# A change to a kernel

A Trainium2 kernel in raw Bass. Each change is traced through the code before it is run; then its result is given, and at the end why.

## The inputs

The reference program's inputs, by name, type and shape:

~~~text
x: float32 [6250, 512]
src: int32 [100000]
dst: int32 [100000]
L0_gnn_W1: float32 [512, 512]
L0_gnn_b1: float32 [512]
L0_gnn_W2: float32 [512, 512]
L0_gnn_b2: float32 [512]
L0_mix_qkv_weight: float32 [1536, 512]
L0_mix_proj_weight: float32 [512, 512]
L0_mix_proj_bias: float32 [512]
L0_ffn_attn_w: float32 [512, 1]
L0_ffn_attn_b: float32 [1]
L0_ffn_gate_w: float32 [512, 8]
L0_ffn_gate_b: float32 [8]
L0_ffn_w1: float32 [8, 512, 256]
L0_ffn_b1: float32 [8, 256]
L0_ffn_w2: float32 [8, 256, 512]
L0_ffn_b2: float32 [8, 512]
~~~

## The kernel

This version passes the check below. Parts that the changes do not touch are left out, as marked.

~~~python
from contextlib import ExitStack
import numpy as np
import concourse.bass as bass
from concourse import mybir
F32, F16, I32, U32 = mybir.dt.float32, mybir.dt.float16, mybir.dt.int32, mybir.dt.uint32
ALU = mybir.AluOpType
ACT = mybir.ActivationFunctionType
AX = mybir.AxisListType
RMAX = bass.bass_isa.ReduceOp.max
P = 128
N, D, E = 6250, 512, 100000
HEAD = 32
NE, H = 8, 256
C = D // P
HC = H // P
T = (N + P - 1) // P
TAIL = N - (T - 1) * P
ROWS = T * P
BLOCKS = (E + P - 1) // P
R = 16
COLS = (BLOCKS + 2 + R - 1) // R * R
ROUNDS = COLS // R
U = 4
RG = R // U
OG = 8
GROUPS = COLS // U
CH = (BLOCKS + P - 1) // P
FULL = BLOCKS // P
XN = 5
XI = 3
G4 = 4
NG = T // G4
EPS_LN = 1e-5
EPS_ATT = 1e-15
EPS_GATE = 1e-9
SX = 2.0 ** 10
SW = 2.0 ** 14
SK = 2.0 ** -19
SP_ = 2.0 ** 14
LOW = -1e30
FAR = 1 << 20
K_, Q_, W_, M_, W1_, HB_, W2_ = range(7)
def real(t):
    return not isinstance(t, int) or 0 <= t < T
def after(eng, sem, count):
    if not isinstance(count, int) or count > 0:
        eng.wait_ge(sem, count)
def pipeline(eng, body, first, lo, hi, last):
    for i in range(first, lo):
        body(i)
    with eng.Fori(lo, hi) as i:
        body(i)
    for i in range(hi, last):
        body(i)
def program(nc, x, src, dst, gw1, gb1, gw2, gb2, qkv_w, proj_w, proj_b, attn_w, attn_b, gate_w, gate_b,
            w1, b1, w2, b2, out):
    ctx = ExitStack()
    with ctx:
        def sb(name, shape, dt):
            return ctx.enter_context(nc.sbuf_tensor(name, shape, dt))
        table = nc.dram_tensor("table", (N, 2 * D), F16, kind="Internal").ap()
        x2_dram = nc.dram_tensor("x2_rows", (ROWS, D), F32, kind="Internal").ap()
        xT = sb("xT", [P, 2 * C, ROWS], F16)
# ... lines 64 to 66 left out
        raw_src = flat[:, o:o + CH * P].bitcast(I32).rearrange("p (a f) -> p a f", a=CH)
        o += CH * P
        raw_dst = flat[:, o:o + CH * P].bitcast(I32).rearrange("p (a f) -> p a f", a=CH)
        o += CH * P
        f_src = flat[:, o:o + CH * P].rearrange("p (a f) -> p a f", a=CH)
        o += CH * P
        f_dst = flat[:, o:o + CH * P].rearrange("p (a f) -> p a f", a=CH)
# ... lines 74 to 78 left out
        wk, wq, wg1, wg2 = (wts[:, k] for k in range(4))
# ... lines 80 to 86 left out
        xnhl = ring[:, 0:XN, :]
        xin = ring32[:, XN:XN + XI, :]
        xn32 = ring32[:, XN + XI:XN + XI + 2, :]
        k32 = ring32[:, XN + XI + 2, :]
# ... lines 91 to 100 left out
        wvT, m32, pT32 = work[:, 0:4], work[:, 0:4], work[:, 4:8]
# ... lines 102 to 116 left out
        ones = sb("ones", [P, P], F32)
# ... lines 118 to 128 left out
        before = sb("before", [P, CH], I32)
# ... lines 130 to 132 left out
        rowi = sb("rowi", [P, 1], F32)
        rowmask = sb("rowmask", [P, 1], F32)
        rowlow = sb("rowlow", [P, 1], F32)
# ... lines 136 to 143 left out
        st6 = sb("st6", [P, 6], F32)
        mv = sb("mv", [P, 2], F32)
        std = sb("std", [P, 1], F32)
        rs0 = sb("rs0", [P, 1], F32)
        rstd = sb("rstd", [P, 1], F32)
# ... lines 149 to 168 left out
        top = sb("top", [P, 8], F32)
        topi = sb("topi", [P, 8], U32)
        gexp = sb("gexp", [P, 2], F32)
        b1t = sb("b1t", [P, 2, HC], F32)
        bank = [ctx.enter_context(nc.psum_tensor(f"bank{k}", [P, D], F32)) for k in range(8)]
        ps_q, ps_o, ps_b, ps_agg, ps_deg, ps_ta, ps_tp, ps_tx = bank
        ps_t = [bank[b][:, :].bitcast(F16).rearrange("p (q n) -> p q n", q=2 * C)[:, 0:C, :] for b in (4, 6)]
        ps_k = bank[5]
        names = """consts pads_made ident_made dve_chain act_chain pool_chain
            edges_loaded biases_loaded small_loaded floats_made turned_edges below_made below_summed
            firsts_made cols_made
            amax_made gmax_made scales_made w_turned w_hi_made w_lo_made
            x_loaded stats_made mv_made std_made rs_made rstd_made xn_made hi_made lo_made table_stored
            t_made t_hi_taken t_lo_taken k_made k32_made khi_made klo_made kacc_made g_made
            ksum_made gt_hi_copied gt_lo_copied vt_made vtm_made m_made m32_made mmax_made mgmax_made mscale_made
            mhi_made mlo_made p2_ready
            arrived released iota_made oh_made oh_used q_made w_made den_made den2_made rec_made p_made turned_ah turned_p
            turned_x2 agg_made dg_made rd_made ah_made ahT_hi ahT_lo pT_hi pT_lo lin_made xa_made x2_made x2_stored
            st2_made mv2_made std2_made rs2_made rstd2_made xn2_made sraw_made sc_made negm_made exp_made
# ... lines 188 to 191 left out
        s = {n: ctx.enter_context(nc.semaphore(n)) for n in names}
        w_loaded = [ctx.enter_context(nc.semaphore(f"w_loaded{k}")) for k in range(6)]
        e_loaded = [ctx.enter_context(nc.semaphore(f"e_loaded{k}")) for k in range(4)]
        slot_loaded = [ctx.enter_context(nc.semaphore(f"slot_loaded{k}")) for k in range(R)]
        block = ctx.enter_context(nc.Block())
        NCONST = 14
        SPLIT = 4 * C
        def cols(t, w=P):
            return bass.ds(t * P, w)
        def one(a, k):
            return a[:, bass.ds(k, 1), :].rearrange("p a f -> p (a f)")
        def bcast(v, n):
            return v.rearrange("(a n) -> a n", a=1).to_broadcast([P, n])
        @block.sync
        def _(sp):
            def weight(k, w):
                sp.dma_start(raw_w[k], w.rearrange("(a p) f -> p a f", p=P)).then_inc(w_loaded[k], 16)
            weight(0, qkv_w[D:2 * D])
            sp.wait_ge(s["pads_made"], 1)
            for raw, dr in ((raw_dst, dst), (raw_src, src)):
                sp.dma_start(raw[:, 0:FULL, :],
                             dr[0:FULL * P * P].rearrange("(k p e) -> p k e", p=P, e=P)).then_inc(s["edges_loaded"], 16)
                o, last = FULL * P * P, BLOCKS - FULL * P - 1
                sp.dma_start(raw[0:last, FULL, :],
                             dr[o:o + last * P].rearrange("(p e) -> p e", e=P)).then_inc(s["edges_loaded"], 16)
                o += last * P
                sp.dma_start(raw[last:last + 1, FULL, 0:E - o],
                             dr[o:E].rearrange("(p e) -> p e", p=1)).then_inc(s["edges_loaded"], 16)
            with nc.allow_non_contiguous_dma(reason="an edge in 128, 3 KB in all"):
                ends = dst[0:(BLOCKS - 1) * P].rearrange("(r e) -> r e", e=P)[:, P - 1:P]
                sp.dma_start(before[1:P, 0:1], ends[0:P - 1, :]).then_inc(s["edges_loaded"], 16)
                sp.dma_start(before[:, 1:FULL], ends[P - 1:FULL * P - 1, :].rearrange("(k p) e -> p (k e)", p=P)
                             ).then_inc(s["edges_loaded"], 16)
                sp.dma_start(before[0:BLOCKS - FULL * P, FULL:FULL + 1], ends[FULL * P - 1:BLOCKS - 1, :]
                             ).then_inc(s["edges_loaded"], 16)
            for k, w in enumerate((qkv_w[0:D], gw1, gw2, qkv_w[2 * D:3 * D], proj_w)):
                weight(k + 1, w)
            def rows(i):
                if real(i):
                    after(sp, s["xn_made"], i - XI + 1)
                    sp.sem_inc(s["turn"], 1)
                    after(sp, s["x_loaded"], 16 * i)
                    n = TAIL if isinstance(i, int) and i == T - 1 else P
                    sp.dma_start(xin[0:n, bass.ds(i % XI, 1), :].rearrange("p a f -> p (a f)"),
                                 x[bass.ds(i * P, n), :]).then_inc(s["x_loaded"], 16)
                t = i - 5
                if real(t):
                    n = TAIL if isinstance(t, int) and t == T - 1 else P
                    after(sp, s["hi_made"], t + 1)
                    after(sp, s["lo_made"], t + 1)
                    after(sp, s["table_stored"], 16 * t)
                    sp.dma_start(table[bass.ds(t * P, n), :],
                                 xnhl[0:n, bass.ds(t % XN, 1), :].rearrange("p a f -> p (a f)")
                                 ).then_inc(s["table_stored"], 16)
            pipeline(sp, rows, 0, 6, T - 1, T + 5)
            sp.wait_ge(s["firsts_made"], 1)
            passes = sp.value_load(first_i[0:1, T + 1:T + 2], min_val=1, max_val=T)
            with sp.Fori(0, passes) as a:
                with sp.Fori(0, ROUNDS) as g:
                    for k in range(R):
                        sp.wait_ge(slot_loaded[k], (a * ROUNDS + g) * 16 + 16)
                        if k % U == U - 1:
                            sp.sem_inc(s["arrived"], 1)
            sp.wait_ge(s["chosen"], 1)
            for e in range(2):
# ... lines 257 to 265 left out
            def group(g):
                whole = not isinstance(g, int) or g < NG
                j = G4 if whole else 1
                after(sp, s["out_stored"], 16 * (g - 1))
                sp.sem_inc(s["turn"], 1)
                after(sp, s["x2g_loaded"], 16 * g)
                sp.dma_start(x2g[:, bass.ds(g % 2, 1), 0:j, :].rearrange("p a j f -> p (a j) f"),
                             x2_dram[bass.ds(g * G4 * P, j * P), :].rearrange("(j p) f -> p j f", p=P)
                             ).then_inc(s["x2g_loaded"], 16)
            def store(g):
                after(sp, s["y_made"], G4 * g + G4)
                sp.dma_start(out[bass.ds(g * G4 * P, G4 * P), :].rearrange("(j p) f -> p j f", p=P),
                             x2g[:, bass.ds(g % 2, 1), :, :].rearrange("p a j f -> p (a j) f")
                             ).then_inc(s["out_stored"], 16)
# ... lines 280 to 294 left out
        def _(pool):
            made = [0]
            def link(ins):
                made[0] += 1
                ins.then_inc(s["pool_chain"], 1)
                pool.wait_ge(s["pool_chain"], made[0])
            imp = dict(allow_small_or_imprecise_dtypes=True)
            link(pool.memset(raw_dst[:, FULL, :], FAR))
            link(pool.memset(raw_src[:, FULL, :], 0))
            link(pool.memset(before[:], 0))
            pool.sem_inc(s["pads_made"], 1)
            link(pool.memset(ident[:], 0.0))
            link(pool.affine_select(out=ident[:], in_=ident[:], compare_op=ALU.not_equal, fill=1.0, base=0,
                                    pattern=[[-1, P]], channel_multiplier=1))
            pool.sem_inc(s["ident_made"], 1)
            pool.memset(amax[:], 0.0).then_inc(s["consts"], 1)
            pool.iota(tile_base[:], pattern=[[P, T + 1]], base=0, channel_multiplier=0, **imp).then_inc(s["consts"], 1)
            link(pool.tensor_copy(ident16[:], ident[:]))
            link(pool.memset(hmask[:], 1.0))
            hm = hmask[:, :].rearrange("p (a c) -> p a c", c=HEAD)
            link(pool.affine_select(out=hm, in_=hm, compare_op=ALU.is_ge, fill=0.0, base=0,
                                    pattern=[[-HEAD, P // HEAD], [0, HEAD]], channel_multiplier=1))
            link(pool.affine_select(out=hm, in_=hm, compare_op=ALU.is_ge, fill=0.0, base=HEAD - 1,
                                    pattern=[[HEAD, P // HEAD], [0, HEAD]], channel_multiplier=-1))
            pool.memset(ones[:], 1.0).then_inc(s["consts"], 1)
            pool.memset(zero16[:], 0.0).then_inc(s["consts"], 1)
            pool.memset(ones16[:], 1.0).then_inc(s["consts"], 1)
            pool.memset(epsc[:], EPS_LN / (SX * SX)).then_inc(s["consts"], 1)
            pool.memset(kacc, 0.0).then_inc(s["consts"], 1)
            pool.iota(iota16[:], pattern=[[1, P]], base=0, channel_multiplier=0, **imp).then_inc(s["consts"], 1)
            pool.iota(uns[:], pattern=[[COLS, T + 1]], base=0, channel_multiplier=0, **imp).then_inc(s["consts"], 1)
            pool.iota(rowi[:], pattern=[[0, 1]], base=0, channel_multiplier=1, **imp).then_inc(s["consts"], 1)
            pool.memset(src_col[:], 0).then_inc(s["consts"], 1)
            pool.memset(dst_col[:], -1.0).then_inc(s["consts"], 1)
            pool.memset(sm[:, :], LOW).then_inc(s["consts"], 1)
            pool.memset(lsum[:], 0.0).then_inc(s["consts"], 1)
            for k in range(3):
                pool.wait_ge(s["amax_made"], k + 1)
                pool.partition_all_reduce(gmax[:, k:k + 1], amax[:, k:k + 1], P, RMAX).then_inc(s["gmax_made"], 1)
            def keys(i):
                if real(i):
                    pool.wait_ge(s["khi_made"], i + 1)
                    pool.tensor_tensor(out=one(khl, i % 2)[:, D:2 * D], in0=k32, in1=one(khl, i % 2)[:, 0:D],
                                       op=ALU.subtract).then_inc(s["klo_made"], 1)
                    after(pool, s["kacc_made"], i)
                    pool.tensor_tensor(out=kacc, in0=kacc, in1=k32, op=ALU.add).then_inc(s["kacc_made"], 1)
            pipeline(pool, keys, 0, 1, T, T)
            pool.wait_ge(s["mmax_made"], 1)
            pool.partition_all_reduce(gmax[:, 3:4], amax[:, 3:4], P, RMAX).then_inc(s["mgmax_made"], 1)
            pool.wait_ge(s["firsts_made"], 1)
            pool.wait_ge(s["cols_made"], 4)
            pool.wait_ge(s["table_stored"], 16 * T)
# ... lines 347 to 356 left out
                        pool.sem_inc(s["turn"], 1)
# ... lines 358 to 368 left out
        def _(pe):
            mm = nc.tensor.matmul
            def three(out_, wh, wl, mh, ml, n, first=True, last=True):
                for c in range(n):
                    mm(out_, wh(c), mh(c), start=first and c == 0, stop=False)
                    mm(out_, wh(c), ml(c), start=False, stop=False)
                for c in range(n):
                    r = mm(out_, wl(c), mh(c), start=False, stop=last and c == n - 1)
                return r
            def turn_weight(k):
                pe.wait_ge(w_loaded[k], 16)
                for c in range(C):
                    n = k * C + c
                    after(pe, s["w_hi_made"], n - 3)
                    after(pe, s["w_lo_made"], min(n - 3, SPLIT))
                    for a in range(C):
                        r = nc.tensor.transpose(bank[n % 4][:, a * P:(a + 1) * P],
                                                raw_w[k][:, a, c * P:(c + 1) * P], ident[:])
                    r.then_inc(s["w_turned"], 1)
            pe.wait_ge(s["ident_made"], 1)
            turn_weight(0)
            pe.wait_ge(s["floats_made"], 2)
            for j, f in enumerate((f_dst, f_src)):
                for k in range(CH):
                    r = nc.tensor.transpose(bank[4 + 2 * j + k // C][:, k % C * P:(k % C + 1) * P], f[:, k, :], ident[:])
                    if k == C - 1 or k == CH - 1:
                        r.then_inc(s["turned_edges"], 1)
            turn_weight(1)
            pe.wait_ge(s["consts"], NCONST)
            pe.wait_ge(s["below_made"], 1)
            pe.wait_ge(s["cols_made"], 1)
            for k in range(CH):
                mm(bank[4][:, 0:T + 1], ones16[:], below[:, k, :], start=(k == 0), stop=(k == CH - 1))
            mm(bank[4][:, T + 1:T + 2], ones16[:], back16[:], start=True, stop=True).then_inc(s["below_summed"], 1)
            for k in range(2, 6):
                turn_weight(k)
            pe.wait_ge(s["w_hi_made"], 6 * C)
            pe.wait_ge(s["w_lo_made"], SPLIT)
            def keys(i):
                t = i + 1
                if real(t):
                    after(pe, s["lo_made"], t + 1)
                    after(pe, s["t_hi_taken"], t)
                    after(pe, s["t_lo_taken"], t)
                    for q in range(2 * C):
                        r = nc.tensor.transpose(ps_t[q // C][:, q % C, :], one(xnhl, t % XN)[:, q * P:(q + 1) * P], ident16[:])
                    r.then_inc(s["t_made"], 1)
                t = i
                if real(t):
                    after(pe, s["t_hi_taken"], t + 1)
                    after(pe, s["t_lo_taken"], t + 1)
                    after(pe, s["k32_made"], t)
                    three(ps_k[:, :], lambda c: xT[:, c, cols(t)], lambda c: xT[:, C + c, cols(t)],
                          lambda c: wk[:, 0, c, :], lambda c: wk[:, 1, c, :], C).then_inc(s["k_made"], 1)
                t = i - 1
                if real(t):
                    pe.wait_ge(s["klo_made"], t + 1)
                    kh, kl, xs = one(khl, t % 2)[:, 0:D], one(khl, t % 2)[:, D:2 * D], one(xnhl, t % XN)
                    st, en = (isinstance(t, int) and t == 0), (isinstance(t, int) and t == T - 1)
                    for c in range(C):
                        mm(bank[c][:, :], xs[:, c * P:(c + 1) * P], kh, start=st, stop=False)
                        mm(bank[c][:, :], xs[:, c * P:(c + 1) * P], kl, start=False, stop=False)
                        r = mm(bank[c][:, :], xs[:, D + c * P:D + (c + 1) * P], kh, start=False, stop=en)
                    r.then_inc(s["g_made"], 1)
# ... lines 433 to 445 left out
            for j in range(C):
                mm(bank[j][:, :], vtm[:, j, :], pT32[:, j, :], start=True, stop=True).then_inc(s["m_made"], 1)
            pe.sem_inc(s["released"], RG)
            pe.sem_inc(s["oh_used"], OG)
# ... lines 450 to 455 left out
                def half(k0, last=False):
                    for k in range(k0, k0 + U // 2):
                        mm(ps_agg[:, :], w[:, k, :], rows[:, k, 0:D], start=False, stop=False, skip_group_check=True)
                        r = mm(ps_agg[:, :], w[:, k, :], rows[:, k, D:2 * D], start=False,
                               stop=last and k == k0 + U // 2 - 1, skip_group_check=True)
                        d = mm(ps_deg[:, 0:1], w[:, k, :], ones16[:, 0:1], start=False, stop=False, skip_group_check=True)
                    return r, d
# ... lines 463 to 550 left out
            def hidden(g, n):
                for b in range(2 * HC):
                    e, hc = b // HC, b % HC
                    after(pe, s["g32_made"], 2 * HC * g - 2 * HC + b + 1)
                    three(bank[b][:, 0:n], lambda c: w1s[:, 0, e, c, hc * P:(hc + 1) * P],
                          lambda c: w1s[:, 1, e, c, hc * P:(hc + 1) * P],
                          lambda c: xT[:, c, bass.ds(g * G4 * P, n)],
                          lambda c: xT[:, C + c, bass.ds(g * G4 * P, n)], C).then_inc(s["z_made"], 1)
            def outs(g, tiles):
                after(pe, s["h_lo"], 2 * HC * g + 2 * HC)
                for j in range(tiles):
                    for e in range(2):
                        after(pe, s["pre_made"], 2 * (G4 * g + j) - 4 + e + 1)
                        hh = hT[:, bass.ds(g % 2, 1)].rearrange("p b a e c n -> p (b a) e c n")
                        three(bank[4 + 2 * (j % 2) + e][:, :],
                              lambda c: hh[:, 0, e, c, j * P:(j + 1) * P], lambda c: hh[:, 1, e, c, j * P:(j + 1) * P],
                              lambda c: w2s[:, 0, e, c, :], lambda c: w2s[:, 1, e, c, :], HC).then_inc(s["eo_made"], 1)
# ... lines 568 to 577 left out
        def _(act):
            F = nc.scalar.activation
            made = [0]
            def link(ins):
                made[0] += 1
                ins.then_inc(s["act_chain"], 1)
                act.wait_ge(s["act_chain"], made[0])
            act.dma_start(biasb[:], bcast(gb1, D)).then_inc(s["biases_loaded"], 16)
            act.dma_start(bias2[:, 0], bcast(gb2, D)).then_inc(s["biases_loaded"], 16)
            act.dma_start(bias3[:, 0], bcast(proj_b, D)).then_inc(s["biases_loaded"], 16)
            act.dma_start(awb[:], attn_w.rearrange("(a n) b -> a (n b)", a=1).to_broadcast([P, D])
                          ).then_inc(s["small_loaded"], 16)
            act.dma_start(abb[:], bcast(attn_b, 1)).then_inc(s["small_loaded"], 16)
            act.dma_start(gbb[:], bcast(gate_b, NE)).then_inc(s["small_loaded"], 16)
            act.dma_start(gwt[:], gate_w.rearrange("(c p) e -> p c e", p=P)).then_inc(s["small_loaded"], 16)
            act.wait_ge(s["edges_loaded"], 144)
            F(f_dst, raw_dst, ACT.Copy).then_inc(s["floats_made"], 1)
            F(f_src, raw_src, ACT.Copy).then_inc(s["floats_made"], 1)
            def split_weight(k, out_, scales, col):
                after(act, s["scales_made"], scales)
                for c in range(C):
                    n = k * C + c
                    act.wait_ge(s["w_turned"], n + 1)
                    if col is None:
                        F(out_[:, c, :], bank[n % 4][:, :], ACT.Copy).then_inc(s["w_hi_made"], 1)
                    else:
                        F(out_[:, 0, c, :], bank[n % 4][:, :], ACT.Copy, scale=scale[:, col:col + 1]
                          ).then_inc(s["w_hi_made"], 1)
            split_weight(0, wk, 1, K_)
            act.wait_ge(s["consts"], NCONST)
            for j, col in enumerate((dst_col, src_col)):
                for h in range(2):
                    w = min(C * P, BLOCKS - h * C * P)
                    act.wait_ge(s["turned_edges"], 2 * j + h + 1)
                    F(col[:, 1 + h * C * P:1 + h * C * P + w], bank[4 + 2 * j + h][:, 0:w], ACT.Copy
                      ).then_inc(s["cols_made"], 1)
            split_weight(1, wq, 2, Q_)
            split_weight(2, wg1, 3, W_)
            split_weight(3, wg2, 3, W_)
            split_weight(4, wvT, 0, None)
            split_weight(5, pT32, 0, None)
            def keys(i):
                t = i + 1
                if real(t):
                    after(act, s["t_made"], t + 1)
                    F(xT[:, 0:C, cols(t)], ps_t[0], ACT.Copy).then_inc(s["t_hi_taken"], 1)
                t = i + 3
                if real(t):
                    after(act, s["xn_made"], t + 1)
                    after(act, s["g_made"], t - XN + 1)
                    after(act, s["table_stored"], 16 * (t - XN + 1))
                    F(one(xnhl, t % XN)[:, 0:D], one(xn32, t % 2), ACT.Copy).then_inc(s["hi_made"], 1)
                t = i + 4
                if real(t):
                    after(act, s["mv_made"], t + 1)
                    after(act, s["rs_made"], t)
                    F(std[:], mv[:, 1:2], ACT.Sqrt, bias=epsc[:], scale=1.0 / (SX * SX)).then_inc(s["std_made"], 1)
                t = i
                if real(t):
                    after(act, s["k32_made"], t + 1)
                    after(act, s["g_made"], t - 1)
                    F(one(khl, t % 2)[:, 0:D], k32, ACT.Copy).then_inc(s["khi_made"], 1)
            pipeline(act, keys, -4, 2, T - 4, T)
            act.wait_ge(s["g_made"], T)
            for c in range(2):
                F(gt32[:, c, :], bank[c][:, :], ACT.Copy).then_inc(s["gt_hi_copied"], 1)
            act.wait_ge(s["mscale_made"], 1)
            for c in range(C):
                r = F(wm[:, 0, c, :], m32[:, c, :], ACT.Copy, scale=scale[:, M_:M_ + 1])
            r.then_inc(s["mhi_made"], 1)
            def layer(i):
                t = i - 3
                if real(t):
                    after(act, s["turned_x2"], t + 1)
                    F(xT[:, 0:C, cols(t)], ps_tx[:, :].rearrange("p (c n) -> p c n", c=C), ACT.Copy).then_inc(s["x2T_hi"], 1)
                t = i - 2
                if real(t):
# ... lines 655 to 658 left out
                if real(t):
                    after(act, s["turned_ah"], t + 1)
                    F(ahT[:, 0], ps_ta[:, :].rearrange("p (c n) -> p c n", c=C), ACT.Copy).then_inc(s["ahT_hi"], 1)
                    after(act, s["turned_p"], t + 1)
                    F(pT[:, 0], ps_tp[:, :].rearrange("p (c n) -> p c n", c=C), ACT.Copy, scale=SP_).then_inc(s["pT_hi"], 1)
                t = i - 2
                if real(t):
# ... lines 666 to 668 left out
                    after(act, s["acc_made"], t)
                    F(accs, acc, ACT.Copy, scale=e2[:, 0:1]).then_inc(s["accs_made"], 1)
                    after(act, s["x2_stored"], 16 * t)
                    after(act, s["x2_made"], t + 1)
                    act.dma_start(x2_dram[bass.ds(t * P, P), :], x2).then_inc(s["x2_stored"], 16)
                t = i
                if real(t):
# ... lines 676 to 681 left out
                    after(act, s["rd_made"], t + 1)
                    F(ah32, ps_agg[:, :], ACT.Copy, scale=rd[:]).then_inc(s["ah_made"], 1)
            pipeline(act, layer, 0, 4, T - 1, T + 3)
            act.wait_ge(s["best_made"], 2)
# ... lines 686 to 688 left out
            act.wait_ge(s["e_scales"], 1)
            F(w1s[:, 0], w1raw, ACT.Copy, scale=scale[:, W1_:W1_ + 1]).then_inc(s["w1_hi"], 1)
            F(w2s[:, 0], w2raw, ACT.Copy, scale=scale[:, W2_:W2_ + 1]).then_inc(s["w2_hi"], 1)
            act.wait_ge(s["b_loaded"], 64)
            def hidden(g, n):
                for b in range(2 * HC):
                    e, hc = b // HC, b % HC
                    after(act, s["z_made"], 2 * HC * g + b + 1)
                    after(act, s["h_lo"], 2 * HC * g - 2 * HC + b + 1)
                    F(g32[:, b, 0:n], bank[b][:, 0:n], ACT.Gelu, bias=b1t[:, e, hc:hc + 1], scale=mix[:, 3:4]
                      ).then_inc(s["g32_made"], 1)
                    after(act, s["g32_made"], 2 * HC * g + b + 1)
                    after(act, s["eo_made"], 2 * G4 * g - 2 * G4)
                    hh = hT[:, bass.ds(g % 2, 1)].rearrange("p b a e c n -> p (b a) e c n")
                    F(hh[:, 0, e, hc, 0:n], g32[:, b, 0:n], ACT.Copy, scale=scale[:, HB_:HB_ + 1]).then_inc(s["h_hi"], 1)
            def outs(g, tiles):
                for j in range(tiles):
                    for e in range(2):
                        m = 2 * (G4 * g + j) + e
                        after(act, s["pre_made"], m + 1)
                        after(act, s["y_half"], m - 3)
                        F(act2[:, j % 2, e], pre[:, j % 2, e], ACT.Gelu).then_inc(s["act_made"], 1)
# ... lines 711 to 720 left out
        def _(dve):
            V = nc.vector
            made = [0]
            def link(ins):
                made[0] += 1
                ins.then_inc(s["dve_chain"], 1)
                dve.wait_ge(s["dve_chain"], made[0])
            def powers(a, b, sw=SW):
                link(V.tensor_scalar(gmax[:, a:b], gmax[:, a:b], 1e-30, None, ALU.max))
                link(V.tensor_scalar(pow2[:, a:b].bitcast(I32), gmax[:, a:b].bitcast(I32), 0x7F800000, None,
                                     ALU.bitwise_and))
                link(V.reciprocal(scale[:, a:b], pow2[:, a:b]))
                link(V.tensor_scalar(scale[:, a:b], scale[:, a:b], sw, None, ALU.mult))
                link(V.tensor_scalar(undo[:, a:b], pow2[:, a:b], 1.0 / sw, None, ALU.mult))
            def largest(k, col):
                dve.wait_ge(w_loaded[k], 16)
                link(V.tensor_reduce(amax[:, col:col + 1], raw_w[k], AX.XY, ALU.max, apply_absolute_value=True))
            def lo_part(k, w, col):
                for c in range(C):
                    n = k * C + c
                    dve.wait_ge(s["w_hi_made"], n + 1)
                    V.scalar_tensor_tensor(out=w[:, 1, c, :], in0=bank[n % 4][:, :], scalar=scale[:, col:col + 1],
                                           in1=w[:, 0, c, :], op0=ALU.mult, op1=ALU.subtract).then_inc(s["w_lo_made"], 1)
            dve.wait_ge(s["ident_made"], 1)
            dve.wait_ge(s["consts"], 2)
            largest(0, K_)
            dve.sem_inc(s["amax_made"], 1)
            dve.wait_ge(s["edges_loaded"], 144)
            V.tensor_tensor(below, raw_dst[:, :, P - 1:P].to_broadcast([P, CH, T + 1]),
                            tile_base[:, None, :].to_broadcast([P, CH, T + 1]), ALU.is_lt)
            V.tensor_tensor(steps[:, :, 0:1], raw_dst[:, :, 0:1], before[:, :, None], ALU.subtract)
            link(V.tensor_tensor(steps[:, :, 1:P], raw_dst[:, :, 1:P], raw_dst[:, :, 0:P - 1], ALU.subtract))
            link(V.tensor_reduce(least[:, 0:1], steps, AX.XY, ALU.min))
            link(V.tensor_scalar(back16[:], least[:, 0:1], 0.0, None, ALU.is_lt))
            dve.sem_inc(s["below_made"], 1)
            dve.wait_ge(s["gmax_made"], 1)
            powers(K_, K_ + 1)
            dve.sem_inc(s["scales_made"], 1)
            lo_part(0, wk, K_)
            largest(1, Q_)
            dve.sem_inc(s["amax_made"], 1)
            largest(2, W_)
            largest(3, 7)
            link(V.tensor_tensor(amax[:, W_:W_ + 1], amax[:, W_:W_ + 1], amax[:, 7:8], ALU.max))
            dve.sem_inc(s["amax_made"], 1)
            dve.wait_ge(s["gmax_made"], 2)
            powers(Q_, Q_ + 1)
            dve.sem_inc(s["scales_made"], 1)
            lo_part(1, wq, Q_)
            dve.wait_ge(s["gmax_made"], 3)
            powers(W_, W_ + 1)
            dve.sem_inc(s["scales_made"], 1)
            lo_part(2, wg1, W_)
            lo_part(3, wg2, W_)
            dve.wait_ge(s["consts"], NCONST)
            dve.wait_ge(s["below_summed"], 1)
            link(V.tensor_copy(firsts[:], bank[4][:, 0:T + 1]))
            link(V.tensor_scalar(firsts[:, 1:T + 1], firsts[:, 1:T + 1], 1.0, None, ALU.add))
            link(V.tensor_scalar(unsorted[:], bank[4][:, T + 1:T + 2], 0.0, None, ALU.is_gt))
            link(V.tensor_scalar(uns[:], uns[:], float(COLS * T - 1), None, ALU.min))
            link(V.tensor_tensor(uns[:], uns[:], firsts[:], ALU.subtract))
            link(V.scalar_tensor_tensor(out=first_i[:, 0:T + 1], in0=uns[:], scalar=unsorted[:], in1=firsts[:],
                                        op0=ALU.mult, op1=ALU.add))
            link(V.tensor_scalar(upper[:], first_i[:, 0:T + 1], U.bit_length() - 2, 1, ALU.arith_shift_right,
                                 ALU.bitwise_and))
            link(V.tensor_scalar(lower[:], upper[:], 1, None, ALU.bitwise_xor))
            link(V.tensor_scalar(first_i[:, 0:T + 1], first_i[:, 0:T + 1], U.bit_length() - 1, None,
                                 ALU.arith_shift_right))
            link(V.tensor_scalar(first_i[:, T + 1:T + 2], unsorted[:], float(T - 1), 1.0, ALU.mult, ALU.add))
            dve.sem_inc(s["firsts_made"], 1)
            link(V.tensor_scalar(rowmask[:], rowi[:], float(TAIL), None, ALU.is_lt))
            link(V.tensor_scalar(rowlow[:], rowmask[:], -LOW, LOW, ALU.mult, ALU.add))
            dve.wait_ge(s["biases_loaded"], 48)
            link(V.tensor_tensor(bias2[:, 0], bias2[:, 0], bias3[:, 0], ALU.add))
            link(V.tensor_tensor(biasb[:], biasb[:], bias2[:, 0], ALU.add))
            def keys(i):
                t = i + 1
                if real(t):
                    after(dve, s["t_made"], t + 1)
                    V.tensor_copy(xT[:, C:2 * C, cols(t)], ps_t[1]).then_inc(s["t_lo_taken"], 1)
                t = i + 3
                if real(t):
                    after(dve, s["std_made"], t + 1)
                    V.reciprocal(rs0[:], std[:]).then_inc(s["rs_made"], 1)
                    after(dve, s["rs_made"], t + 1)
                    m = rowmask[:] if isinstance(t, int) and t == T - 1 else ones[:, 0:1]
                    V.tensor_scalar(rstd[:], rs0[:], m, None, ALU.mult).then_inc(s["rstd_made"], 1)
                    after(dve, s["rstd_made"], t + 1)
                    after(dve, s["hi_made"], t - 1)
                    V.tensor_scalar(one(xn32, t % 2), one(xin, t % XI), mv[:, 0:1], rstd[:],
                                    ALU.subtract, ALU.mult).then_inc(s["xn_made"], 1)
                t = i + 2
                if real(t):
                    after(dve, s["hi_made"], t + 1)
                    V.tensor_tensor(one(xnhl, t % XN)[:, D:2 * D], one(xn32, t % 2), one(xnhl, t % XN)[:, 0:D],
                                    ALU.subtract).then_inc(s["lo_made"], 1)
                t = i + 4
                if real(t):
                    after(dve, s["x_loaded"], 16 * t + 16)
                    V.bn_stats(st6[:], one(xin, t % XI)).then_inc(s["stats_made"], 1)
                    after(dve, s["stats_made"], t + 1)
                    after(dve, s["xn_made"], t)
                    dve.sem_inc(s["turn"], 1)
                    V.bn_aggr(mv[:], st6[:]).then_inc(s["mv_made"], 1)
                t = i
                if real(t):
                    after(dve, s["k_made"], t + 1)
                    after(dve, s["kacc_made"], t)
                    V.tensor_scalar(k32, ps_k[:, :], SK, 0.0, ALU.mult, ALU.max).then_inc(s["k32_made"], 1)
            pipeline(dve, keys, -4, 2, T - 4, T)
            dve.wait_ge(s["g_made"], T)
            for c in (2, 3):
                V.tensor_copy(gt32[:, c, :], bank[c][:, :]).then_inc(s["gt_lo_copied"], 1)
            dve.wait_ge(s["ksum_made"], 1)
            link(V.tensor_scalar(kinv[:], bank[6][:, 0:C], 1e-30, None, ALU.max))
            link(V.reciprocal(kinv[:], kinv[:]))
            link(V.tensor_scalar(kinv[:], kinv[:], 1.0 / SX, None, ALU.mult))
            link(V.tensor_tensor(mix[:, 0:1], undo[:, K_:K_ + 1], undo[:, Q_:Q_ + 1], ALU.mult))
            link(V.tensor_scalar(mix[:, 0:1], mix[:, 0:1], 1.0 / (SX * SX * SK), None, ALU.mult))
            link(V.tensor_scalar(ksb[:], bank[7][:, :], mix[:, 0:1], None, ALU.mult))
            link(V.tensor_scalar(mix[:, 1:2], undo[:, W_:W_ + 1], 1.0 / SX, None, ALU.mult))
            dve.wait_ge(s["vt_made"], 1)
            V.tensor_tensor(vtm, bank[4][:, :].rearrange("p (a f) -> p a f", a=C),
# ... lines 844 to 860 left out
            def layer(i):
# ... lines 862 to 868 left out
                    dve.sem_inc(s["turn"], 1)
# ... lines 870 to 876 left out
                if real(t):
                    after(dve, s["x2T_hi"], t + 1)
                    V.tensor_tensor(xT[:, C:2 * C, cols(t)], ps_tx[:, :].rearrange("p (c n) -> p c n", c=C),
                                    xT[:, 0:C, cols(t)], ALU.subtract).then_inc(s["x2T_lo"], 1)
                t = i - 2
                if real(t):
# ... lines 883 to 885 left out
                    V.scalar_tensor_tensor(out=x2, in0=ps_o[:, :], scalar=mix[:, 1:2], in1=xb,
                                           op0=ALU.mult, op1=ALU.add).then_inc(s["xa_made"], 1)
                    after(dve, s["xa_made"], t + 1)
                    V.scalar_tensor_tensor(out=x2, in0=ps_b[:, :], scalar=mix[:, 2:3], in1=x2,
                                           op0=ALU.mult, op1=ALU.add).then_inc(s["x2_made"], 1)
                    after(dve, s["x2_made"], t + 1)
                    V.bn_stats(st6[:], x2).then_inc(s["st2_made"], 1)
                    after(dve, s["st2_made"], t + 1)
                    dve.sem_inc(s["turn"], 1)
                    V.bn_aggr(mv[:], st6[:]).then_inc(s["mv2_made"], 1)
                t = i - 1
                if real(t):
                    after(dve, s["ahT_hi"], t + 1)
                    V.tensor_tensor(ahT[:, 1], ps_ta[:, :].rearrange("p (c n) -> p c n", c=C), ahT[:, 0],
                                    ALU.subtract).then_inc(s["ahT_lo"], 1)
                    after(dve, s["pT_hi"], t + 1)
                    V.scalar_tensor_tensor(out=pT[:, 1], in0=ps_tp[:, :].rearrange("p (c n) -> p c n", c=C),
# ... lines 903 to 905 left out
                if real(t):
# ... lines 907 to 909 left out
                    after(dve, s["turned_x2"], t)
                    V.tensor_scalar(xn2, x2, mv[:, 0:1], rstd[:], ALU.subtract, ALU.mult).then_inc(s["xn2_made"], 1)
                    after(dve, s["xn2_made"], t + 1)
                    V.scalar_tensor_tensor(out=accs, in0=xn2, scalar=1.0 / SX, in1=awb[:], op0=ALU.mult, op1=ALU.mult,
                                           accum_out=sraw[:]).then_inc(s["sraw_made"], 1)
                    after(dve, s["sraw_made"], t + 1)
                    after(dve, s["m_kept"], t)
                    V.tensor_scalar(sm[:, 1:2], sraw[:], abb[:], None, ALU.add).then_inc(s["sc_made"], 1)
                    if isinstance(t, int) and t == T - 1:
                        dve.wait_ge(s["sc_made"], t + 1)
# ... lines 920 to 924 left out
                if real(t):
# ... lines 926 to 932 left out
                    after(dve, s["den_made"], t + 1)
                    V.tensor_scalar(den2[:], den[:], EPS_ATT, None, ALU.add).then_inc(s["den2_made"], 1)
                    after(dve, s["den2_made"], t + 1)
                    V.reciprocal(den[:], den2[:]).then_inc(s["rec_made"], 1)
# ... lines 937 to 941 left out
                if real(t):
# ... lines 943 to 945 left out
                    V.scalar_tensor_tensor(out=lsum[:], in0=lsum[:], scalar=e2[:, 0:1], in1=e2[:, 1:2],
                                           op0=ALU.mult, op1=ALU.add).then_inc(s["l_made"], 1)
                    V.scalar_tensor_tensor(out=acc, in0=xn2, scalar=e2[:, 1:2], in1=accs,
                                           op0=ALU.mult, op1=ALU.add).then_inc(s["acc_made"], 1)
                t = i - 1
                if real(t):
                    after(dve, s["x_loaded2"], 16 * t + 16)
                    V.tensor_tensor(xb, x_in, biasb[:], ALU.add).then_inc(s["xb_made"], 1)
                t = i
                if real(t):
# ... lines 956 to 971 left out
            link(V.tensor_copy(plb, pld[:, 0:C, None].to_broadcast([P, C, P])))
            dve.wait_ge(s["small_loaded"], 64)
            dve.sem_inc(s["plb_made"], 1)
            dve.wait_ge(s["logits_made"], 1)
# ... lines 976 to 1006 left out
            V.scalar_tensor_tensor(out=w1s[:, 1].rearrange(flat1), in0=w1raw.rearrange(flat1),
                                   scalar=scale[:, W1_:W1_ + 1], in1=w1s[:, 0].rearrange(flat1),
                                   op0=ALU.mult, op1=ALU.subtract).then_inc(s["w1_lo"], 1)
            dve.wait_ge(s["w2_hi"], 1)
            V.scalar_tensor_tensor(out=w2s[:, 1].rearrange(flat2), in0=w2raw.rearrange(flat2),
                                   scalar=scale[:, W2_:W2_ + 1], in1=w2s[:, 0].rearrange(flat2),
                                   op0=ALU.mult, op1=ALU.subtract).then_inc(s["w2_lo"], 1)
            def hidden(g, n):
                for b in range(2 * HC):
                    e, hc = b // HC, b % HC
                    after(dve, s["h_hi"], 2 * HC * g + b + 1)
                    hh = hT[:, bass.ds(g % 2, 1)].rearrange("p b a e c n -> p (b a) e c n")
                    V.scalar_tensor_tensor(out=hh[:, 1, e, hc, 0:n], in0=g32[:, b, 0:n], scalar=scale[:, HB_:HB_ + 1],
                                           in1=hh[:, 0, e, hc, 0:n], op0=ALU.mult, op1=ALU.subtract
                                           ).then_inc(s["h_lo"], 1)
            def outs(g, tiles):
                def add(j):
                    y = x2g[:, bass.ds(g % 2, 1), j, :].rearrange("p a f -> p (a f)")
                    if j == 0:
# ... lines 1026 to 1055 left out
_INS = ['x', 'src', 'dst', 'L0_gnn_W1', 'L0_gnn_b1', 'L0_gnn_W2', 'L0_gnn_b2', 'L0_mix_qkv_weight',
        'L0_mix_proj_weight', 'L0_mix_proj_bias', 'L0_ffn_attn_w', 'L0_ffn_attn_b', 'L0_ffn_gate_w',
        'L0_ffn_gate_b', 'L0_ffn_w1', 'L0_ffn_b1', 'L0_ffn_w2', 'L0_ffn_b2']
def kernel(**inputs):
# ... lines 1060 to 1063 left out
    for name in _INS:
        a = np.ascontiguousarray(inputs[name])
        arrays[f"in_{name}"] = a
        args.append(nc.dram_tensor(f"in_{name}", a.shape, mybir.dt.from_np(a.dtype), kind="ExternalInput").ap())
    args.append(nc.dram_tensor("out_x", (N, D), F32, kind="ExternalOutput").ap())
# ... lines 1069 to 1072 left out
~~~

## The check

Each version is built for the chip and then run in the instruction-level simulator with its race detector on. The run must end, and the outputs must be finite and agree with the reference within bounds. A version can fail by a data race, a semaphore race, a deadlock, NaN or inf, wrong values, a read of memory that it has not written, or a refusal by the build. The simulator fills memory that was never written with NaN and refuses most reads of bytes that still belong to an earlier tile.

## Change 1, to the kernel above

~~~diff
--- before.py
+++ after.py
@@ -175,7 +175,7 @@
         ps_t = [bank[b][:, :].bitcast(F16).rearrange("p (q n) -> p q n", q=2 * C)[:, 0:C, :] for b in (4, 6)]
         ps_k = bank[5]
         names = """consts pads_made ident_made dve_chain act_chain pool_chain
-            edges_loaded biases_loaded small_loaded floats_made turned_edges below_made below_summed
+            edges_loaded biases_loaded small_loaded floats_made turned_edges below_made below_summed counts_read
             firsts_made cols_made
             amax_made gmax_made scales_made w_turned w_hi_made w_lo_made
             x_loaded stats_made mv_made std_made rs_made rstd_made xn_made hi_made lo_made table_stored
@@ -224,8 +224,8 @@
                              ).then_inc(s["edges_loaded"], 16)
                 sp.dma_start(before[0:BLOCKS - FULL * P, FULL:FULL + 1], ends[FULL * P - 1:BLOCKS - 1, :]
                              ).then_inc(s["edges_loaded"], 16)
-            for k, w in enumerate((qkv_w[0:D], gw1, gw2, qkv_w[2 * D:3 * D], proj_w)):
-                weight(k + 1, w)
+            for k, w in ((1, qkv_w[0:D]), (2, gw1), (3, gw2)):
+                weight(k, w)
             def rows(i):
                 if real(i):
                     after(sp, s["xn_made"], i - XI + 1)
@@ -243,7 +243,11 @@
                     sp.dma_start(table[bass.ds(t * P, n), :],
                                  xnhl[0:n, bass.ds(t % XN, 1), :].rearrange("p a f -> p (a f)")
                                  ).then_inc(s["table_stored"], 16)
-            pipeline(sp, rows, 0, 6, T - 1, T + 5)
+            for i in range(XI):
+                rows(i)
+            weight(4, qkv_w[2 * D:3 * D])
+            weight(5, proj_w)
+            pipeline(sp, rows, XI, 6, T - 1, T + 5)
             sp.wait_ge(s["firsts_made"], 1)
             passes = sp.value_load(first_i[0:1, T + 1:T + 2], min_val=1, max_val=T)
             with sp.Fori(0, passes) as a:
@@ -309,6 +313,7 @@
             pool.sem_inc(s["ident_made"], 1)
             pool.memset(amax[:], 0.0).then_inc(s["consts"], 1)
             pool.iota(tile_base[:], pattern=[[P, T + 1]], base=0, channel_multiplier=0, **imp).then_inc(s["consts"], 1)
+            pool.iota(rowi[:], pattern=[[0, 1]], base=0, channel_multiplier=1, **imp).then_inc(s["consts"], 1)
             link(pool.tensor_copy(ident16[:], ident[:]))
             link(pool.memset(hmask[:], 1.0))
             hm = hmask[:, :].rearrange("p (a c) -> p a c", c=HEAD)
@@ -323,7 +328,6 @@
             pool.memset(kacc, 0.0).then_inc(s["consts"], 1)
             pool.iota(iota16[:], pattern=[[1, P]], base=0, channel_multiplier=0, **imp).then_inc(s["consts"], 1)
             pool.iota(uns[:], pattern=[[COLS, T + 1]], base=0, channel_multiplier=0, **imp).then_inc(s["consts"], 1)
-            pool.iota(rowi[:], pattern=[[0, 1]], base=0, channel_multiplier=1, **imp).then_inc(s["consts"], 1)
             pool.memset(src_col[:], 0).then_inc(s["consts"], 1)
             pool.memset(dst_col[:], -1.0).then_inc(s["consts"], 1)
             pool.memset(sm[:, :], LOW).then_inc(s["consts"], 1)
@@ -404,6 +408,7 @@
                 turn_weight(k)
             pe.wait_ge(s["w_hi_made"], 6 * C)
             pe.wait_ge(s["w_lo_made"], SPLIT)
+            pe.wait_ge(s["counts_read"], 1)
             def keys(i):
                 t = i + 1
                 if real(t):
@@ -590,9 +595,6 @@
             act.dma_start(abb[:], bcast(attn_b, 1)).then_inc(s["small_loaded"], 16)
             act.dma_start(gbb[:], bcast(gate_b, NE)).then_inc(s["small_loaded"], 16)
             act.dma_start(gwt[:], gate_w.rearrange("(c p) e -> p c e", p=P)).then_inc(s["small_loaded"], 16)
-            act.wait_ge(s["edges_loaded"], 144)
-            F(f_dst, raw_dst, ACT.Copy).then_inc(s["floats_made"], 1)
-            F(f_src, raw_src, ACT.Copy).then_inc(s["floats_made"], 1)
             def split_weight(k, out_, scales, col):
                 after(act, s["scales_made"], scales)
                 for c in range(C):
@@ -604,6 +606,9 @@
                         F(out_[:, 0, c, :], bank[n % 4][:, :], ACT.Copy, scale=scale[:, col:col + 1]
                           ).then_inc(s["w_hi_made"], 1)
             split_weight(0, wk, 1, K_)
+            act.wait_ge(s["edges_loaded"], 144)
+            F(f_dst, raw_dst, ACT.Copy).then_inc(s["floats_made"], 1)
+            F(f_src, raw_src, ACT.Copy).then_inc(s["floats_made"], 1)
             act.wait_ge(s["consts"], NCONST)
             for j, col in enumerate((dst_col, src_col)):
                 for h in range(2):
@@ -612,10 +617,6 @@
                     F(col[:, 1 + h * C * P:1 + h * C * P + w], bank[4 + 2 * j + h][:, 0:w], ACT.Copy
                       ).then_inc(s["cols_made"], 1)
             split_weight(1, wq, 2, Q_)
-            split_weight(2, wg1, 3, W_)
-            split_weight(3, wg2, 3, W_)
-            split_weight(4, wvT, 0, None)
-            split_weight(5, pT32, 0, None)
             def keys(i):
                 t = i + 1
                 if real(t):
@@ -637,7 +638,13 @@
                     after(act, s["k32_made"], t + 1)
                     after(act, s["g_made"], t - 1)
                     F(one(khl, t % 2)[:, 0:D], k32, ACT.Copy).then_inc(s["khi_made"], 1)
-            pipeline(act, keys, -4, 2, T - 4, T)
+            for i in range(-4, -1):
+                keys(i)
+            split_weight(2, wg1, 3, W_)
+            split_weight(3, wg2, 3, W_)
+            split_weight(4, wvT, 0, None)
+            split_weight(5, pT32, 0, None)
+            pipeline(act, keys, -1, 2, T - 4, T)
             act.wait_ge(s["g_made"], T)
             for c in range(2):
                 F(gt32[:, c, :], bank[c][:, :], ACT.Copy).then_inc(s["gt_hi_copied"], 1)
@@ -742,9 +749,13 @@
                     V.scalar_tensor_tensor(out=w[:, 1, c, :], in0=bank[n % 4][:, :], scalar=scale[:, col:col + 1],
                                            in1=w[:, 0, c, :], op0=ALU.mult, op1=ALU.subtract).then_inc(s["w_lo_made"], 1)
             dve.wait_ge(s["ident_made"], 1)
-            dve.wait_ge(s["consts"], 2)
+            dve.wait_ge(s["consts"], 3)
             largest(0, K_)
             dve.sem_inc(s["amax_made"], 1)
+            dve.wait_ge(s["gmax_made"], 1)
+            powers(K_, K_ + 1)
+            dve.sem_inc(s["scales_made"], 1)
+            lo_part(0, wk, K_)
             dve.wait_ge(s["edges_loaded"], 144)
             V.tensor_tensor(below, raw_dst[:, :, P - 1:P].to_broadcast([P, CH, T + 1]),
                             tile_base[:, None, :].to_broadcast([P, CH, T + 1]), ALU.is_lt)
@@ -753,10 +764,6 @@
             link(V.tensor_reduce(least[:, 0:1], steps, AX.XY, ALU.min))
             link(V.tensor_scalar(back16[:], least[:, 0:1], 0.0, None, ALU.is_lt))
             dve.sem_inc(s["below_made"], 1)
-            dve.wait_ge(s["gmax_made"], 1)
-            powers(K_, K_ + 1)
-            dve.sem_inc(s["scales_made"], 1)
-            lo_part(0, wk, K_)
             largest(1, Q_)
             dve.sem_inc(s["amax_made"], 1)
             largest(2, W_)
@@ -767,6 +774,44 @@
             powers(Q_, Q_ + 1)
             dve.sem_inc(s["scales_made"], 1)
             lo_part(1, wq, Q_)
+            link(V.tensor_scalar(rowmask[:], rowi[:], float(TAIL), None, ALU.is_lt))
+            link(V.tensor_scalar(rowlow[:], rowmask[:], -LOW, LOW, ALU.mult, ALU.add))
+            def keys(i):
+                t = i + 1
+                if real(t):
+                    after(dve, s["t_made"], t + 1)
+                    V.tensor_copy(xT[:, C:2 * C, cols(t)], ps_t[1]).then_inc(s["t_lo_taken"], 1)
+                t = i + 3
+                if real(t):
+                    after(dve, s["std_made"], t + 1)
+                    V.reciprocal(rs0[:], std[:]).then_inc(s["rs_made"], 1)
+                    after(dve, s["rs_made"], t + 1)
+                    m = rowmask[:] if isinstance(t, int) and t == T - 1 else ones[:, 0:1]
+                    V.tensor_scalar(rstd[:], rs0[:], m, None, ALU.mult).then_inc(s["rstd_made"], 1)
+                    after(dve, s["rstd_made"], t + 1)
+                    after(dve, s["hi_made"], t - 1)
+                    V.tensor_scalar(one(xn32, t % 2), one(xin, t % XI), mv[:, 0:1], rstd[:],
+                                    ALU.subtract, ALU.mult).then_inc(s["xn_made"], 1)
+                t = i + 2
+                if real(t):
+                    after(dve, s["hi_made"], t + 1)
+                    V.tensor_tensor(one(xnhl, t % XN)[:, D:2 * D], one(xn32, t % 2), one(xnhl, t % XN)[:, 0:D],
+                                    ALU.subtract).then_inc(s["lo_made"], 1)
+                t = i + 4
+                if real(t):
+                    after(dve, s["x_loaded"], 16 * t + 16)
+                    V.bn_stats(st6[:], one(xin, t % XI)).then_inc(s["stats_made"], 1)
+                    after(dve, s["stats_made"], t + 1)
+                    after(dve, s["xn_made"], t)
+                    dve.sem_inc(s["turn"], 1)
+                    V.bn_aggr(mv[:], st6[:]).then_inc(s["mv_made"], 1)
+                t = i
+                if real(t):
+                    after(dve, s["k_made"], t + 1)
+                    after(dve, s["kacc_made"], t)
+                    V.tensor_scalar(k32, ps_k[:, :], SK, 0.0, ALU.mult, ALU.max).then_inc(s["k32_made"], 1)
+            for i in range(-4, -1):
+                keys(i)
             dve.wait_ge(s["gmax_made"], 3)
             powers(W_, W_ + 1)
             dve.sem_inc(s["scales_made"], 1)
@@ -777,6 +822,8 @@
             link(V.tensor_copy(firsts[:], bank[4][:, 0:T + 1]))
             link(V.tensor_scalar(firsts[:, 1:T + 1], firsts[:, 1:T + 1], 1.0, None, ALU.add))
             link(V.tensor_scalar(unsorted[:], bank[4][:, T + 1:T + 2], 0.0, None, ALU.is_gt))
+            dve.sem_inc(s["counts_read"], 1)
+            pipeline(dve, keys, -1, 2, T - 4, T)
             link(V.tensor_scalar(uns[:], uns[:], float(COLS * T - 1), None, ALU.min))
             link(V.tensor_tensor(uns[:], uns[:], firsts[:], ALU.subtract))
             link(V.scalar_tensor_tensor(out=first_i[:, 0:T + 1], in0=uns[:], scalar=unsorted[:], in1=firsts[:],
@@ -788,46 +835,9 @@
                                  ALU.arith_shift_right))
             link(V.tensor_scalar(first_i[:, T + 1:T + 2], unsorted[:], float(T - 1), 1.0, ALU.mult, ALU.add))
             dve.sem_inc(s["firsts_made"], 1)
-            link(V.tensor_scalar(rowmask[:], rowi[:], float(TAIL), None, ALU.is_lt))
-            link(V.tensor_scalar(rowlow[:], rowmask[:], -LOW, LOW, ALU.mult, ALU.add))
             dve.wait_ge(s["biases_loaded"], 48)
             link(V.tensor_tensor(bias2[:, 0], bias2[:, 0], bias3[:, 0], ALU.add))
             link(V.tensor_tensor(biasb[:], biasb[:], bias2[:, 0], ALU.add))
-            def keys(i):
-                t = i + 1
-                if real(t):
-                    after(dve, s["t_made"], t + 1)
-                    V.tensor_copy(xT[:, C:2 * C, cols(t)], ps_t[1]).then_inc(s["t_lo_taken"], 1)
-                t = i + 3
-                if real(t):
-                    after(dve, s["std_made"], t + 1)
-                    V.reciprocal(rs0[:], std[:]).then_inc(s["rs_made"], 1)
-                    after(dve, s["rs_made"], t + 1)
-                    m = rowmask[:] if isinstance(t, int) and t == T - 1 else ones[:, 0:1]
-                    V.tensor_scalar(rstd[:], rs0[:], m, None, ALU.mult).then_inc(s["rstd_made"], 1)
-                    after(dve, s["rstd_made"], t + 1)
-                    after(dve, s["hi_made"], t - 1)
-                    V.tensor_scalar(one(xn32, t % 2), one(xin, t % XI), mv[:, 0:1], rstd[:],
-                                    ALU.subtract, ALU.mult).then_inc(s["xn_made"], 1)
-                t = i + 2
-                if real(t):
-                    after(dve, s["hi_made"], t + 1)
-                    V.tensor_tensor(one(xnhl, t % XN)[:, D:2 * D], one(xn32, t % 2), one(xnhl, t % XN)[:, 0:D],
-                                    ALU.subtract).then_inc(s["lo_made"], 1)
-                t = i + 4
-                if real(t):
-                    after(dve, s["x_loaded"], 16 * t + 16)
-                    V.bn_stats(st6[:], one(xin, t % XI)).then_inc(s["stats_made"], 1)
-                    after(dve, s["stats_made"], t + 1)
-                    after(dve, s["xn_made"], t)
-                    dve.sem_inc(s["turn"], 1)
-                    V.bn_aggr(mv[:], st6[:]).then_inc(s["mv_made"], 1)
-                t = i
-                if real(t):
-                    after(dve, s["k_made"], t + 1)
-                    after(dve, s["kacc_made"], t)
-                    V.tensor_scalar(k32, ps_k[:, :], SK, 0.0, ALU.mult, ALU.max).then_inc(s["k32_made"], 1)
-            pipeline(dve, keys, -4, 2, T - 4, T)
             dve.wait_ge(s["g_made"], T)
             for c in (2, 3):
                 V.tensor_copy(gt32[:, c, :], bank[c][:, :]).then_inc(s["gt_lo_copied"], 1)
~~~

### Trace

1. The hunks, in order.
 - names: new semaphore `counts_read`.
 - SP: weights 1 to 3 stay early; `rows(0..2)` (`xin` slots 0 to 2, `x_loaded`) come next, then weights 4 and 5, then `pipeline(sp, rows, XI, 6, ...)`.
 - Pool: the `rowi` iota moves up to be the third `consts` increment.
 - PE: `wait_ge(counts_read, 1)` before its keys loop (banks 4 and 6).
 - ACT: the `f_dst` and `f_src` copies go after `split_weight(0)`; splits 2 to 5 go after keys(-4..-2); the pipeline starts at -1.
 - DVE: `consts` wait 2 becomes 3; powers and `lo_part(0)` go before the edge work; `rowmask`, `rowlow` and `keys` move up; keys(-4..-2) run before `gmax_made` 3; `counts_read` is incremented after `unsorted`; the key pipeline runs before the `uns` chain.

2. Trip counts. N=6250 gives T=49 and TAIL=106. SP runs rows 0,1,2, then range(3,6), the Fori, and the tail to T+5: each i once. ACT and DVE run -4,-3,-2, then range(-1,2), the Fori 2..T-4, and the tail to T: each i once. The `real(t)` tests still receive Python integers in the split part.

3. `consts`. Pool now increments for amax, tile_base, rowi, ones, zero16, ones16, epsc, kacc, iota16, uns, src_col, dst_col, sm and lsum: 14, equal to `NCONST`. Can DVE's wait for 3 be met by another three? The fourth increment, `ones`, is issued after linked operations. The Trainium skill describes GpSimd as a strict FIFO queue per core, and an instruction completes only when all eight cores do, so the first three completions are amax, tile_base and rowi. `rowmask` then reads a written `rowi`, and both mask writes are linked.

4. Does DVE read `ones[:, 0:1]` too early? keys(-3) uses it for `rstd` at t=0, while DVE's own wait for `NCONST` now comes later. The read follows `after(dve, s["std_made"], 1)`. ACT issues that Sqrt only after `act.wait_ge(s["consts"], NCONST)`, so the memset of `ones` precedes it. The wait for `gmax_made` gives a second path. The same ACT wait covers `epsc`. Closed by the `std_made` wait.

5. Opening phase, checked for a cycle. DVE: `largest(0)` needs w_loaded[0]; amax_made=1. Pool finishes its constants and raises gmax_made=1. DVE's powers give scales_made=1. PE's `turn_weight(0)` needs only ident and weight 0 (n=0..3 wait for at most 0). ACT split 0 raises w_hi_made to 4, and `lo_part(0)` raises w_lo_made to 4. None of these needs an edge.
 ACT then waits for edges 144 and raises floats_made to 2. PE transposes the edges into banks 4 to 7. ACT raises cols_made to 4. DVE makes `below`, then amax_made 2 and 3, and weights 1 to 3 come from SP before any SP wait on keys. PE `turn_weight(1)`, n=4..7, needs w_hi and w_lo of 1..4: met. ACT split 1 needs scales 2, which DVE raises from gmax 2. `lo_part(1)` ends with w_lo=8. No cycle.

6. Key prologue, by hand.
 - DVE keys(-4): x_loaded 16, then mv_made=1. ACT keys(-4): std_made=1.
 - DVE keys(-3): std 1, rs_made=1, xn_made=1; tile 1's statistics, xn_made>=1, mv_made=2. ACT keys(-3): xn 1, hi_made=1; mv 2 and rs 1, std_made=2.
 - DVE keys(-2): std 2, xn_made=2; hi 1, lo_made=1; x_loaded 48, mv_made=3. ACT keys(-2): xn 2, hi_made=2; mv 3 and rs 2, std_made=3.
 These need tiles 0 to 2 only. SP's rows 0 to 2 wait for `xn_made` counts of -2, -1 and 0, which emit no wait, and for `x_loaded` 16 and 32 between the transfers, so each 16 belongs to one tile. SP's row 3 waits for xn_made 1, which frees slot 0.
 `st6`, `mv`, `std` and `rs0` have one slot each. Across the inserted splits, tile 2's `mv` and `std` stay live; `powers` and `lo_part` write gmax, pow2, scale, undo and weight halves, so by name they do not overwrite them.

7. Middle phase. DVE takes gmax 3, raises scales_made to 3, and enters `lo_part(2)`. PE turned n=8..11 with w_hi and w_lo waits of 5..8, met. ACT split 2 raises w_hi to 12, DVE w_lo to 12; PE n=12..15 needs 9..12; both reach 16. For n=16..23 PE needs w_hi 13..20 and w_lo at most 16: met. Weights 4 and 5 were issued before SP's row 3, so no SP wait on keys stands before them. w_hi_made reaches 24.
 Does the later weight load collide? Each has its own `raw_w[k]` and `w_loaded[k]`; in the previous version all six were in flight without waits between them, which required disjoint destinations.

8. Bank 4. DVE reads it as `firsts` and `unsorted`, both linked, while PE's first key transpose writes `ps_t[0]` in bank 4. The old order hung on lo_made coming after those reads; now lo_made=1 comes before them. Is bank 4 overwritten too soon? PE waits for `counts_read` 1, and DVE issues that `sem_inc` after the link wait on `unsorted`. DVE gets there without any PE key: it needs `below_summed`, which PE raises before weights 2 to 5. Ordered, no cycle. Banks 5 to 7 were read by ACT's column copies, which precede w_hi 24 on ACT; banks 0 to 3 are covered by w_hi 24 and w_lo 16.

9. `xT` against the raw buffers. The definition of `flat` is left out; it may be a view of `xT`. First xT writes are ACT and DVE at i=-1, after t_made 1, which PE raises after w_hi 24, w_lo 16 and counts_read. By then the raw weights, the float edges and `below` have been read by PE, and DVE's `largest` and `steps` precede in its linked chain. Safe under that reading.

10. Ring writes now earlier. `xn32` slots 0 and 1 and `xnhl` slots 0 and 1 are written before below_summed may be reached. If `below` lay in those ring slots, that would race with PE's read; the lines that place `below` and `steps` are left out. `raw_src` through `f_dst` are cut from `flat`, and the unsprinted definitions follow them there. That is an unseen line, not a finding.

11. The `uns` chain now follows the keys. `firsts` and `unsorted` are kept in between; no printed key line writes them. Waiters on `firsts_made` are SP after its rows and Pool after `mmax_made`, neither needed by keys. PE and Pool keys wait for no count raised later. The biases are summed after the keys and before the layer code. No count is stranded.

12. Forecast. No printed line gives a cycle, an early read or an unmatched count. The riskiest new access is PE's transpose into bank 4 against DVE's read of the counts, closed by `pe.wait_ge(s["counts_read"], 1)`; next is `ones` in keys(-3), closed by `std_made`. The remaining doubt is the unprinted placement of `below`. A pass is expected.

Verdict before the run: it passes the check (chance of passing: 87 in 100).

### Result

The version passed the check.

## Why change 1 passed

A near version failed with a data race:

~~~text
PsumBankConflict: PSUM bank conflict (core 0): PE WRITE(bank4) and the earlier DVE READ(bank4) both use PSUM bank 4, partitions 0-31, and nothing orders them: the earlier instruction is DVE instruction #59 and engine PE is only synchronized with DVE instructions through #56.
Prior Instruction I-4625 : DVE TensorScalarPtr wait:S[dve_chain]>=27 out=[dt.float32@unsorted_set:[[1, 128], [1, 1]]] in=[dt.float32@bank4_set+50:[[512, 128], [1, 1]], 0] op0=AluOpType.is_gt reverse0=False op1=AluOpType.bypass reverse1=False apply_transpose=False is_tensor_scalar_addr=False is_scalar_tensor_tensor=False is_tensor_tensor_scan=False negate_second_output=False  update:S[dve_chain]++1
[cut]
~~~

From that version to this one:

~~~diff
--- before.py
+++ after.py
@@ -176,5 +176,5 @@
         ps_k = bank[5]
         names = """consts pads_made ident_made dve_chain act_chain pool_chain
-            edges_loaded biases_loaded small_loaded floats_made turned_edges below_made below_summed
+            edges_loaded biases_loaded small_loaded floats_made turned_edges below_made below_summed counts_read
             firsts_made cols_made
             amax_made gmax_made scales_made w_turned w_hi_made w_lo_made
@@ -409,4 +409,5 @@
             pe.wait_ge(s["w_hi_made"], 6 * C)
             pe.wait_ge(s["w_lo_made"], SPLIT)
+            pe.wait_ge(s["counts_read"], 1)
             def keys(i):
                 t = i + 1
@@ -822,4 +823,5 @@
             link(V.tensor_scalar(firsts[:, 1:T + 1], firsts[:, 1:T + 1], 1.0, None, ALU.add))
             link(V.tensor_scalar(unsorted[:], bank[4][:, T + 1:T + 2], 0.0, None, ALU.is_gt))
+            dve.sem_inc(s["counts_read"], 1)
             pipeline(dve, keys, -1, 2, T - 4, T)
             link(V.tensor_scalar(uns[:], uns[:], float(COLS * T - 1), None, ALU.min))
~~~

The change lets DVE's `keys(-4)` to `keys(-2)` run before the counts leave bank 4. In the old order every key step of DVE stood after the linked reads `firsts` and `unsorted`, so PE's `after(pe, s["lo_made"], t + 1)` also ordered PE behind those reads. Now `lo_made` reaches 1 before them, and that wait no longer protects the bank.

PE's first key transposes write `ps_t[0]`, a view of bank 4. PE's other waits before them are `w_hi_made` 24, which ACT raises without waiting for DVE's reads, and `w_lo_made` 16, which DVE raises before its reads. The new `pe.wait_ge(s["counts_read"], 1)` closes the gap: DVE issues the increment after the link wait on the `unsorted` instruction, so both reads have completed.

The near version lacks exactly the name, the wait and the increment. Its message names a PE write and DVE instruction #59, the `is_gt` read of bank 4 into `unsorted`, with PE synchronized only through #56. The PE instruction is cut from the print; it is likely the first key transpose into `ps_t[0]`.

The deciding rule is the message's: two engines using one PSUM bank and the same partitions must be ordered. The PSUM page agrees and describes a hardware collision error. The near version was not run on a chip.

The trace in hindsight. The forecast was right, and step 8 decided it: the `lo_made` cover was lost and `counts_read` replaced it.

Step 2 holds in "range(3,6), the Fori, and the tail to T+5: each i once": recounted, 0 to 2, 3 to 5, 6 to 47 and 48 to 53 each run once, so it stands. The 14 `consts` increments and the weight counts 24 and 16 also recount correctly. 

Steps 9 and 10 rested on left-out lines: the placement of `flat`, `below` and `steps`. The pass settles both doubts for the simulator's race detector, and the cycle checks of steps 5 to 7 and 11 for this run; it settles nothing about the chip.

To carry over. When work of one engine is moved ahead of its reads of a PSUM bank, check whether another engine's wait on that work was what kept its next write to the bank behind those reads, and look for a new semaphore raised after the last read completes.
